# A change to a kernel

A Trainium2 kernel in raw Bass. Each change is traced through the code before it is run; then its result is given, and at the end why.

## The inputs

From the reference program:

~~~python
kernel_name = 'mk_dlrm_tower_d1_rec_r8_9929d6'
~~~

The reference program's inputs, by name, type and shape:

~~~text
dense_ctx: float32 [1024, 16]
ids: int32 [1024, 32]
tbl_0: float32 [12500, 32]
tbl_1: float32 [1250, 32]
tbl_2: float32 [125000, 32]
tbl_3: float32 [12500, 32]
tbl_4: float32 [12500, 32]
tbl_5: float32 [12500, 32]
tbl_6: float32 [1000, 32]
tbl_7: float32 [125000, 32]
tbl_8: float32 [125000, 32]
tbl_9: float32 [12500, 32]
tbl_10: float32 [1000, 32]
tbl_11: float32 [1000, 32]
tbl_12: float32 [1000, 32]
tbl_13: float32 [1000, 32]
tbl_14: float32 [1000, 32]
tbl_15: float32 [1250, 32]
tbl_16: float32 [125000, 32]
tbl_17: float32 [1250, 32]
tbl_18: float32 [1000, 32]
tbl_19: float32 [125000, 32]
tbl_20: float32 [125000, 32]
tbl_21: float32 [125000, 32]
tbl_22: float32 [1000, 32]
tbl_23: float32 [1250, 32]
tbl_24: float32 [1250, 32]
tbl_25: float32 [12500, 32]
tbl_26: float32 [1250, 32]
tbl_27: float32 [1250, 32]
tbl_28: float32 [1000, 32]
tbl_29: float32 [1000, 32]
tbl_30: float32 [1000, 32]
tbl_31: float32 [1250, 32]
W_top1: float32 [145, 512]
b_top1: float32 [512]
W_top2: float32 [512, 256]
b_top2: float32 [256]
W_top3: float32 [256, 1]
L0_rec_W0: float32 [128, 1024]
L0_rec_b0: float32 [128]
L0_rec_W1: float32 [128, 2048]
L0_rec_b1: float32 [128]
L0_rec_W2: float32 [1, 2048]
L0_rec_b2: float32 [1]
~~~

## The kernel

This version passes the check below.

~~~python
from contextlib import ExitStack
import concourse.bass as bass
from concourse import mybir
F32 = mybir.dt.float32
F32R = mybir.dt.float32r
I32 = mybir.dt.int32
ALU = mybir.AluOpType
ACT = mybir.ActivationFunctionType
AX_X = mybir.AxisListType.X
P = 128
BANK = 512
BATCH, FIELDS, DIM = 1024, 32, 32
HID = 64
CHUNK = 1024
ROWS = CHUNK // DIM
CHUNKS = BATCH * DIM // CHUNK
QUADS = P // FIELDS
PART = CHUNK // QUADS
GATHERS = PART // DIM
ROLLS = 4
H_ROLL = 16
UNROLL = 4
PAIR = 2
PAIRS0 = ROLLS // PAIR
PAIRS1 = ROLLS
RING = 3
SPLIT_RING = 2
DENSE = 16
TOP1, TOP2 = 512, 256
M1, M2 = TOP1 // P, TOP2 // P
BATCH_HALVES = BATCH // BANK
def x_shift(quad, b):
    return ROLLS * quad + b
def first0(c):
    return (c - 1) * (PAIRS0 + PAIRS1) + PAIRS0 if not isinstance(c, int) or c > 0 else 0
def first1(c):
    return c * (PAIRS0 + PAIRS1) + PAIRS0 + (0 if is_last(c) else PAIRS0)
def slot0(c):
    return first0(c) % RING if isinstance(c, int) else first0(1) % RING
def slot1(c):
    return first1(c) % RING if isinstance(c, int) else first1(1) % RING
def is_last(c):
    return isinstance(c, int) and c == CHUNKS - 1
def is_first(c):
    return isinstance(c, int) and c == 0
def not_first(c, n=1):
    return not isinstance(c, int) or c >= n
def y_partition(j):
    return FIELDS * j
assert (PAIRS0 + PAIRS1) % RING == 0 and PAIRS1 % SPLIT_RING == 0
def build_tower(nc, gather_ids, row_base, table, w0, w0_swapped, w1_whole, w1_split, w2, b0, b1, b2,
                dense_t, wt1a, wt1b, bt1, wt2, bt2, wt3, out):
    with ExitStack() as ctx:
        def sb(name, shape, dt=F32):
            return ctx.enter_context(nc.sbuf_tensor(name, shape, dt))
        def psum(name, cols):
            return ctx.enter_context(nc.psum_tensor(name, [P, cols], F32))
        def sem(name):
            return ctx.enter_context(nc.semaphore(name))
        eye_dram = nc.dram_tensor("eye_dram", [QUADS * FIELDS], F32).ap()
        x_dram = nc.dram_tensor("x_dram", [CHUNKS, 2, FIELDS, CHUNK], F32).ap()
        w0_sb = sb("w0_sb", [P, ROLLS, P])
        w16_sb = sb("w16_sb", [P, QUADS, P], F32R)
        w1_sb = sb("w1_sb", [P, PAIRS1 * PAIR, P])
        w1_hi = sb("w1_hi", [P, PAIRS1 * PAIR, P], F32R)
        w1_lo = sb("w1_lo", [P, PAIRS1 * PAIR, P], F32R)
        w2_sb = sb("w2_sb", [P, 2, P])
        b0_sb = sb("b0_sb", [P, 1])
        b1_sb = sb("b1_sb", [P, 1])
        b2_sb = sb("b2_sb", [P, 1])
        eye_row = sb("eye_row", [1, QUADS * FIELDS])
        quad_ones = sb("quad_ones", [P, FIELDS])
        wt1a_sb = sb("wt1a_sb", [P, TOP1])
        wt1b_sb = sb("wt1b_sb", [P, TOP1])
        wt2_sb = sb("wt2_sb", [P, M1, TOP2])
        wt3_sb = sb("wt3_sb", [P, M2])
        bt1_sb = sb("bt1_sb", [P, M1])
        bt2_sb = sb("bt2_sb", [P, M2])
        ids_sb = sb("ids_sb", [P, CHUNKS * GATHERS], I32)
        base_sb = sb("base_sb", [P, UNROLL * GATHERS], I32)
        rows_sb = sb("rows_sb", [P, UNROLL * GATHERS], I32)
        table_warm = sb("table_warm", [P, 1])
        gathered = sb("gathered", [P, UNROLL, PART])
        x_part16 = sb("x_part16", [P, 2, PART])
        x_base = sb("x_base", [P, 2, CHUNK])
        x_roll = sb("x_roll", [P, 2, ROLLS, CHUNK])
        h_roll = sb("h_roll", [P, 2, ROLLS, CHUNK])
        raw16 = sb("raw16", [P, PART])
        hi16 = sb("hi16", [P, PART], F32R)
        lo16 = sb("lo16", [P, PART], F32R)
        prod = sb("prod", [P, RING, PAIR, CHUNK])
        raw = sb("raw", [P, PAIR, CHUNK])
        prod_hi = sb("prod_hi", [P, SPLIT_RING, PAIR, CHUNK], F32R)
        prod_lo = sb("prod_lo", [P, SPLIT_RING, PAIR, CHUNK], F32R)
        direct = sb("direct", [P, 2, CHUNK])
        h2 = sb("h2", [P, 2, BANK])
        h2x = sb("h2x", [P, UNROLL, PART])
        z2_sb = sb("z2_sb", [P, PART])
        z2_sum = sb("z2_sum", [P, CHUNKS // UNROLL * (PART // DIM)])
        top_a = sb("top_a", [P, BATCH])
        top_b = sb("top_b", [P, BATCH])
        early = h_roll[:, 1, 0:3, :].rearrange("p a (t n) -> p (a t) n", n=P)
        w0_swap, w16_raw, w16_swap, w16_rest = [early[:, 4 * k:4 * (k + 1), :] for k in range(4)]
        w1_raw = early[:, 16:24, :]
        mlp1 = h_roll[:, 0, :, :]
        mlp1_hi = prod_hi[:, :, :, :].rearrange("p s k n -> p (s k) n")
        mlp1_lo = prod_lo[:, :, :, :].rearrange("p s k n -> p (s k) n")
        wt2_hi = w1_hi[:, :, :].rearrange("p t n -> p (t n)").rearrange("p (k n) -> p k n", n=TOP2)
        wt2_lo = w1_lo[:, :, :].rearrange("p t n -> p (t n)").rearrange("p (k n) -> p k n", n=TOP2)
        mlp2 = x_roll[:, 0, 0:M2, :]
        y_sb = direct[:, 0, 0:BANK]
        z0_ps = psum("z0_ps", CHUNK)
        z1_ps = psum("z1_ps", CHUNK)
        u_ps = psum("u_ps", PART)
        z2_ps = psum("z2_ps", PART)
        mlp_ps = psum("mlp_ps", 2 * BANK)
        mlp_banks = [t[:, k * BANK:(k + 1) * BANK] for t in (z0_ps, mlp_ps, z1_ps) for k in range(2)]
        ids_loaded = sem("ids_loaded")
        rows_made = sem("rows_made")
        gather_done = [sem(f"gather_done{u}") for u in range(UNROLL)]
        x_stored = [sem(f"x_stored{s}") for s in range(2)]
        x_base_loaded = [sem(f"x_base_loaded{s}") for s in range(2)]
        x_part16_loaded = [sem(f"x_part16_loaded{s}") for s in range(2)]
        x_roll_loaded = [[sem(f"x_roll_loaded{s}_{b}") for b in range(ROLLS)] for s in range(2)]
        w0_loaded = sem("w0_loaded")
        w1_loaded = sem("w1_loaded")
        biases_loaded = sem("biases_loaded")
        mlp_loaded = sem("mlp_loaded")
        w16_loaded = sem("w16_loaded")
        w0_ready = sem("w0_ready")
        w16_summed = sem("w16_summed")
        w16_hi_ready = sem("w16_hi_ready")
        w16_rest_ready = sem("w16_rest_ready")
        w16_rest_placed = sem("w16_rest_placed")
        w16_ready = sem("w16_ready")
        w1_hi_ready = sem("w1_hi_ready")
        w1_ready = sem("w1_ready")
        eye_zeroed = sem("eye_zeroed")
        eye_made = sem("eye_made")
        eye_stored = sem("eye_stored")
        ones_ready = sem("ones_ready")
        top_b_zeroed = sem("top_b_zeroed")
        raw16_ready = sem("raw16_ready")
        hi16_ready = sem("hi16_ready")
        lo16_ready = sem("lo16_ready")
        pairs16_used = sem("pairs16_used")
        first_tile_ready = sem("first_tile_ready")
        prod_ready = sem("prod_ready")
        prod_used = sem("prod_used")
        raw_ready = sem("raw_ready")
        hi_ready = sem("hi_ready")
        lo_ready = sem("lo_ready")
        split_used = sem("split_used")
        u_done = sem("u_done")
        z2_done = sem("z2_done")
        h1_ready = sem("h1_ready")
        h1_rolled = [[sem(f"h1_rolled{s}_{a}") for a in range(1, ROLLS)] for s in range(2)]
        direct0_ready = sem("direct0_ready")
        direct1_ready = sem("direct1_ready")
        h2_ready = sem("h2_ready")
        h2x_ready = sem("h2x_ready")
        direct_summed = sem("direct_summed")
        z2_relu = sem("z2_relu")
        z2_summed = sem("z2_summed")
        z2_row = [sem(f"z2_row{j}") for j in range(BATCH_HALVES)]
        mlp_done = sem("mlp_done")
        mlp_relu = sem("mlp_relu")
        mlp1_rounded = sem("mlp1_rounded")
        mlp1_split = sem("mlp1_split")
        wt2_hi_ready = sem("wt2_hi_ready")
        wt2_ready = sem("wt2_ready")
        y_ready = [sem(f"y_ready{j}") for j in range(BATCH_HALVES)]
        y_stored = sem("y_stored")
        def wait(eng, s, value):
            if not isinstance(value, int) or value > 0:
                eng.wait_ge(s, value)
        def settled(eng, value):
            return value if isinstance(value, int) else eng.snap(eng.to_reg(value))
        def over_chunks(eng, step):
            groups = CHUNKS // UNROLL
            for u in range(UNROLL):
                step(u, u, 0)
            with eng.Fori(1, groups - 1) as group:
                for u in range(UNROLL):
                    step(group * UNROLL + u, u, group)
            for u in range(UNROLL):
                step((groups - 1) * UNROLL + u, u, groups - 1)
        def row_of_z2(eng, j, u):
            groups = CHUNKS // UNROLL // BATCH_HALVES
            rows = PART // DIM
            sums = slice(j * groups * rows, (j + 1) * groups * rows)
            row = top_b[0:1, u * BATCH // UNROLL:(u + 1) * BATCH // UNROLL].rearrange("p (q g) -> p q g", q=QUADS)
            eng.dma_start(row[:, :, sums], z2_sum[FIELDS * u:FIELDS * u + QUADS, sums]).then_inc(z2_row[j], 16)
        def half_batch(top, j):
            cols = BATCH // (UNROLL * QUADS) // BATCH_HALVES
            return top.rearrange("p (a g) -> p a g", a=UNROLL * QUADS)[:, :, j * cols:(j + 1) * cols]
        block = ctx.enter_context(nc.Block())
        @block.gpsimd
        def _(pool):
            nc.gpsimd.memset(eye_row[:, :], 0.0).then_inc(eye_zeroed, 1)
            pool.wait_ge(eye_zeroed, 1)
            nc.gpsimd.memset(eye_row[:, 0:(QUADS - 1) * (FIELDS + 1) + 1:FIELDS + 1], 1.0).then_inc(eye_made, 1)
            pool.wait_ge(ids_loaded, 32)
            def gather_group(group):
                cols = UNROLL * GATHERS
                made = settled(pool, group + 1)
                freed = [0 if isinstance(group, int) else settled(pool, (group - 1) * UNROLL + u + 1)
                         for u in range(UNROLL)]
                for u in range(UNROLL):
                    wait(pool, gather_done[u], 16 * GATHERS * group)
                nc.gpsimd.tensor_tensor(rows_sb[:, :], ids_sb[:, bass.ds(group * cols, cols)], base_sb[:, :],
                                        ALU.add).then_inc(rows_made, 1)
                pool.wait_ge(ids_loaded, 32)
                pool.wait_ge(rows_made, made)
                for u in range(UNROLL):
                    pool.wait_ge(ids_loaded, 32)
                    wait(pool, h2x_ready, freed[u])
                    for g in range(GATHERS):
                        col = u * GATHERS + g
                        nc.gpsimd.indirect_dma_start(
                            gathered[:, u, g * DIM:(g + 1) * DIM], None, table,
                            bass.IndirectOffsetOnAxis(ap=rows_sb[:, col:col + 1], axis=0),
                        ).then_inc(gather_done[u], 16)
            gather_group(0)
            with pool.Fori(1, CHUNKS // UNROLL) as group:
                gather_group(group)
        @block.sync
        def _(sp):
            def store_x(c, u, group):
                at = c * (2 * FIELDS * CHUNK)
                sp.wait_ge(gather_done[u], (group + 1) * (16 * GATHERS))
                for copy in range(2):
                    to = bass.AP(x_dram.tensor, at + copy * (FIELDS * CHUNK),
                                 [[CHUNK, FIELDS], [PART, QUADS], [1, PART]])
                    sp.dma_start(to, gathered[:, u, :]).then_inc(x_stored[u % 2], 16)
            def load_x(c, u):
                s = u % 2
                at = c * (2 * FIELDS * CHUNK)
                reuses = not_first(c, 2)
                stored = settled(sp, 16 * (c - s + 2))
                if reuses:
                    before = settled(sp, c - 1)
                    products0_before = settled(sp, first0(c - 2) + PAIRS0)
                    products1_before = [settled(sp, first1(c - 2) + b + 1) for b in range(ROLLS)]
                sp.wait_ge(x_stored[s], stored)
                if reuses:
                    sp.wait_ge(prod_ready, products0_before)
                sp.dma_start(x_base[:, s, :], bass.AP(x_dram.tensor, at, [[CHUNK, FIELDS], [0, QUADS], [1, CHUNK]])
                             ).then_inc(x_base_loaded[s], 16)
                for b in range(ROLLS):
                    if reuses:
                        sp.wait_ge(prod_ready, products1_before[b])
                        if b == 0 and is_first(c - 2):
                            sp.wait_ge(raw_ready, 1)
                    src = bass.AP(x_dram.tensor, at + x_shift(0, b) * CHUNK,
                                  [[CHUNK, FIELDS], [x_shift(1, 0) * CHUNK, QUADS], [1, CHUNK]])
                    sp.dma_start(x_roll[:, s, b, :], src).then_inc(x_roll_loaded[s][b], 16)
                if reuses:
                    sp.wait_ge(raw16_ready, before)
                sp.dma_start(x_part16[:, s, :], bass.AP(x_dram.tensor, at + FIELDS // 2 * CHUNK,
                                                        [[CHUNK, FIELDS], [PART, QUADS], [1, PART]])
                             ).then_inc(x_part16_loaded[s], 16)
            def step(c, u, group):
                store_x(c, u, group)
                load_x(c, u)
            sp.dma_start(ids_sb[:, :], gather_ids).then_inc(ids_loaded, 16)
            sp.wait_ge(eye_made, 1)
            sp.dma_start(eye_dram.rearrange("(o n) -> o n", o=1), eye_row[:, :]).then_inc(eye_stored, 16)
            sp.wait_ge(eye_stored, 16)
            sp.dma_start(quad_ones[:, :], bass.AP(eye_dram.tensor, 0, [[0, FIELDS], [FIELDS, QUADS], [1, FIELDS]])
                         ).then_inc(ones_ready, 16)
            over_chunks(sp, step)
            sp.wait_ge(top_b_zeroed, 1)
            for j in range(BATCH_HALVES):
                sp.wait_ge(z2_summed, CHUNKS // UNROLL // BATCH_HALVES * (j + 1))
                for u in range(UNROLL):
                    if j < BATCH_HALVES - 1 or u % 2 == 1:
                        row_of_z2(sp, j, u)
        @block.vector
        def _(dve):
            nc.vector.memset(top_b[:, :], 0.0).then_inc(top_b_zeroed, 1)
            dve.wait_ge(w0_loaded, 32)
            nc.vector.tensor_tensor(w0_sb[:, :, :], w0_sb[:, :, :], w0_swap, ALU.add).then_inc(w0_ready, 1)
            dve.wait_ge(w16_loaded, 32)
            nc.vector.tensor_tensor(w16_raw, w16_raw, w16_swap, ALU.add).then_inc(w16_summed, 1)
            dve.wait_ge(w16_summed, 1)
            nc.vector.tensor_copy(w16_sb[:, :, :], w16_raw).then_inc(w16_hi_ready, 1)
            dve.wait_ge(w16_hi_ready, 1)
            nc.vector.tensor_tensor(w16_rest, w16_raw, w16_sb[:, :, :], ALU.subtract).then_inc(w16_rest_ready, 1)
            def twice(ap):
                return ap.unsqueeze(1).to_broadcast([P, PAIR, CHUNK])
            def whole(n, slot, in0, in1):
                wait(dve, prod_used, n - RING + 1)
                nc.vector.tensor_tensor(prod[:, slot % RING, :, :], in0, in1, ALU.mult).then_inc(prod_ready, 1)
            def products0(c, u, group):
                s = u % 2
                dve.wait_ge(x_base_loaded[s], (c - s + 2) * 8)
                if is_first(c):
                    dve.wait_ge(x_roll_loaded[s][0], 16)
                    nc.vector.tensor_tensor(prod[:, 0, 0, :], x_base[:, s, :], x_roll[:, s, 0, :], ALU.mult
                                            ).then_inc(first_tile_ready, 1)
                    dve.wait_ge(x_roll_loaded[s][1], 16)
                    nc.vector.tensor_tensor(prod[:, 0, 1, :], x_base[:, s, :], x_roll[:, s, 1, :], ALU.mult
                                            ).then_inc(prod_ready, 1)
                for k in range(1 if is_first(c) else 0, PAIRS0):
                    for b in range(k * PAIR, (k + 1) * PAIR):
                        dve.wait_ge(x_roll_loaded[s][b], (c - s + 2) * 8)
                    whole(first0(c) + k, slot0(c) + k, twice(x_base[:, s, :]), x_roll[:, s, k * PAIR:(k + 1) * PAIR, :])
                dve.wait_ge(gather_done[u], (group + 1) * (16 * GATHERS))
                dve.wait_ge(x_part16_loaded[s], (c - s + 2) * 8)
                wait(dve, lo16_ready, c)
                nc.vector.tensor_tensor(raw16[:, :], gathered[:, u, :], x_part16[:, s, :], ALU.mult
                                        ).then_inc(raw16_ready, 1)
            def split_rest16(c):
                dve.wait_ge(hi16_ready, c + 1)
                wait(dve, pairs16_used, c)
                nc.vector.tensor_tensor(lo16[:, :], raw16[:, :], hi16[:, :], ALU.subtract).then_inc(lo16_ready, 1)
            def split_product(c, u, b):
                s = u % 2
                if b == 0:
                    for a in range(PAIR, ROLLS):
                        dve.wait_ge(h1_rolled[s][a - 1], (c - s + 2) * 16)
                wait(dve, lo_ready, c * PAIRS1 + b)
                nc.vector.tensor_tensor(raw[:, :, :], h_roll[:, s, PAIR:2 * PAIR, :], twice(x_roll[:, s, b, :]),
                                        ALU.mult).then_inc(raw_ready, 1)
            def split_rest(c, b):
                dve.wait_ge(hi_ready, c * PAIRS1 + b + 1)
                slot = b % SPLIT_RING
                nc.vector.tensor_tensor(prod_lo[:, slot, :, :], raw[:, :, :], prod_hi[:, slot, :, :], ALU.subtract
                                        ).then_inc(lo_ready, 1)
            def layer2(c, u, group):
                dve.wait_ge(u_done, c + 1)
                wait(dve, z2_done, group)
                nc.vector.tensor_tensor(h2x[:, u, :], u_ps[:, :], gathered[:, u, :], ALU.mult).then_inc(h2x_ready, 1)
            def sum_direct(c, u, group):
                dve.wait_ge(direct0_ready, c + 1)
                dve.wait_ge(direct1_ready, c + 1)
                rows = PART // DIM
                sums = top_a[:, u * BATCH // UNROLL:(u + 1) * BATCH // UNROLL].rearrange("p (q g) -> p q g", q=QUADS)
                nc.vector.tensor_reduce(sums[:, :, bass.ds(group * rows, rows)],
                                        direct[:, u % 2, :].rearrange("p (q r d) -> p q r d", q=QUADS, d=DIM),
                                        AX_X, ALU.add).then_inc(direct_summed, 1)
            def sum_z2(group):
                dve.wait_ge(z2_relu, group + 1)
                cols = PART // DIM
                nc.vector.tensor_reduce(z2_sum[:, bass.ds(group * cols, cols)],
                                        z2_sb[:, :].rearrange("p (r d) -> p r d", d=DIM),
                                        AX_X, ALU.add).then_inc(z2_summed, 1)
            def step(c, u, group):
                s = u % 2
                if not is_last(c):
                    products0(c + 1, (u + 1) % UNROLL, group if u < UNROLL - 1 else group + 1)
                dve.wait_ge(h1_ready, 2 * (c + 1))
                dve.wait_ge(h1_rolled[s][0], (c - s + 2) * 16)
                for b in range(ROLLS):
                    split_last = b == 0 and is_first(c)
                    if not split_last:
                        split_product(c, u, b)
                    if b == 0 and not is_last(c):
                        split_rest16(c + 1)
                    whole(first1(c) + b, slot1(c) + b, h_roll[:, s, 0:PAIR, :], twice(x_roll[:, s, b, :]))
                    if split_last:
                        split_product(c, u, b)
                    if b == 1 and not_first(c):
                        sum_direct(c - 1, (u - 1) % UNROLL, group if u else group - 1)
                    split_rest(c, b)
                    if b == 1 and not_first(c):
                        layer2(c - 1, (u - 1) % UNROLL, group if u else group - 1)
                    if b == 3 and u == 1 and not_first(c, UNROLL):
                        sum_z2(group - 1)
            dve.wait_ge(w16_rest_placed, 16)
            nc.vector.tensor_copy(w16_sb[:, :, :], w16_raw).then_inc(w16_ready, 1)
            products0(0, 0, 0)
            split_rest16(0)
            dve.wait_ge(w1_loaded, 48)
            nc.vector.tensor_copy(w1_hi[:, :, :], w1_raw).then_inc(w1_hi_ready, 1)
            dve.wait_ge(w1_hi_ready, 1)
            nc.vector.tensor_tensor(w1_lo[:, :, :], w1_raw, w1_hi[:, :, :], ALU.subtract).then_inc(w1_ready, 1)
            over_chunks(dve, step)
            layer2(CHUNKS - 1, UNROLL - 1, CHUNKS // UNROLL - 1)
            sum_direct(CHUNKS - 1, UNROLL - 1, CHUNKS // UNROLL - 1)
            sum_z2(CHUNKS // UNROLL - 1)
            dve.wait_ge(mlp_loaded, 16 * 7)
            dve.wait_ge(split_used, CHUNKS * PAIRS1)
            nc.vector.tensor_copy(wt2_hi, wt2_sb[:, :, :]).then_inc(wt2_hi_ready, 1)
            dve.wait_ge(wt2_hi_ready, 1)
            nc.vector.tensor_tensor(wt2_lo, wt2_sb[:, :, :], wt2_hi, ALU.subtract).then_inc(wt2_ready, 1)
            for n in range(BATCH_HALVES * M1):
                j, m = divmod(n, M1)
                cols = slice(j * BANK, (j + 1) * BANK)
                dve.wait_ge(mlp1_rounded, n + 1)
                nc.vector.tensor_tensor(mlp1_lo[:, m, cols], mlp1[:, m, cols], mlp1_hi[:, m, cols], ALU.subtract
                                        ).then_inc(mlp1_split, 1)
            n = BATCH_HALVES * (M1 + M2) + 1
            dve.wait_ge(mlp_done, n + 1)
            p = y_partition(1)
            nc.vector.tensor_copy(y_sb[p:p + 1, :], mlp_banks[n % len(mlp_banks)][p:p + 1, :]).then_inc(y_ready[1], 1)
        @block.tensor
        def _(pe):
            def mm(*args, **kw):
                return nc.tensor.matmul(*args, **kw)
            def over_banks(ps, weights, tile, start=False, stop=False):
                for j in range(CHUNK // BANK):
                    cols = slice(j * BANK, (j + 1) * BANK)
                    last = mm(ps[:, cols], weights, tile[:, cols], start=start, stop=stop)
                return last
            def whole(ps, n, slot, weights, start=False, stop=False):
                first = isinstance(n, int) and n == 0
                pe.wait_ge(first_tile_ready if first else prod_ready, 1 if first else n + 1)
                over_banks(ps, weights[:, 0, :], prod[:, slot % RING, 0, :], start=start)
                if first:
                    pe.wait_ge(prod_ready, 1)
                return over_banks(ps, weights[:, 1, :], prod[:, slot % RING, 1, :], stop=stop).then_inc(prod_used, 1)
            def split(ps, c, b, stop=False):
                pe.wait_ge(lo_ready, c * PAIRS1 + b + 1)
                slot = b % SPLIT_RING
                for k in range(PAIR):
                    t = b * PAIR + k
                    over_banks(ps, w1_hi[:, t, :], prod_hi[:, slot, k, :])
                    over_banks(ps, w1_hi[:, t, :], prod_lo[:, slot, k, :])
                    last = over_banks(ps, w1_lo[:, t, :], prod_hi[:, slot, k, :], stop=stop and k == PAIR - 1)
                return last.then_inc(split_used, 1)
            def layer0(c, u):
                wait(pe, h1_ready, 2 * c)
                wait(pe, direct0_ready, c)
                for k in range(PAIRS0):
                    whole(z0_ps, first0(c) + k, slot0(c) + k, w0_sb[:, k * PAIR:(k + 1) * PAIR, :], start=k == 0)
            def layer0_pairs16(c):
                pe.wait_ge(lo16_ready, c + 1)
                for q in range(QUADS):
                    cols = slice(q * PART, (q + 1) * PART)
                    mm(z0_ps[:, cols], w16_sb[:, q, :], hi16[:, :], start=False, stop=False)
                    last = mm(z0_ps[:, cols], w16_sb[:, q, :], lo16[:, :], start=False,
                              stop=(q + 1) * PART % BANK == 0)
                last.then_inc(pairs16_used, 1)
            def layer2_u(c, u):
                pe.wait_ge(h2_ready, 2 * (c + 1))
                wait(pe, h2x_ready, c)
                for t in range(2):
                    last = mm(u_ps[:, :], w2_sb[:, t, :], h2[:, u % 2, t * PART:(t + 1) * PART],
                              start=t == 0, stop=t == 1)
                last.then_inc(u_done, 1)
            def layer2_sum(h2x_count, z2_relu_count):
                pe.wait_ge(h2x_ready, h2x_count)
                wait(pe, z2_relu, z2_relu_count)
                for u in range(UNROLL):
                    last = mm(z2_ps[FIELDS * u:FIELDS * (u + 1), :], quad_ones[:, :], h2x[:, u, :],
                              start=True, stop=True)
                last.then_inc(z2_done, 1)
            def step(c, u, group):
                if not is_last(c):
                    layer0(c + 1, (u + 1) % UNROLL)
                    layer0_pairs16(c + 1)
                wait(pe, h2_ready, 2 * c)
                wait(pe, direct1_ready, c)
                for b in range(ROLLS):
                    whole(z1_ps, first1(c) + b, slot1(c) + b, w1_sb[:, b * PAIR:(b + 1) * PAIR, :], start=b == 0)
                    split(z1_ps, c, b, stop=b == ROLLS - 1)
                    if b == 0 and not_first(c):
                        layer2_u(c - 1, (u - 1) % UNROLL)
                    if b == 2 and u == 0 and not_first(c):
                        layer2_sum(c, group - 1)
            pe.wait_ge(w0_ready, 1)
            layer0(0, 0)
            pe.wait_ge(w16_ready, 1)
            layer0_pairs16(0)
            pe.wait_ge(w1_ready, 1)
            pe.wait_ge(ones_ready, 16)
            over_chunks(pe, step)
            banks = len(mlp_banks)
            def free_bank(n):
                wait(pe, mlp_relu, n - banks + 1)
                return mlp_banks[n % banks]
            def top1_a(n):
                j, m = divmod(n, M1)
                mm(free_bank(n), wt1a_sb[:, m * P:(m + 1) * P], half_batch(top_a[:, :], j),
                   start=True, stop=False)
            def top1_b(n):
                j, m = divmod(n, M1)
                mm(mlp_banks[n % banks], wt1b_sb[:, m * P:(m + 1) * P], half_batch(top_b[:, :], j),
                   start=False, stop=True).then_inc(mlp_done, 1)
            pe.wait_ge(mlp_loaded, 16 * 7)
            pe.wait_ge(direct0_ready, CHUNKS)
            pe.wait_ge(h1_ready, 2 * CHUNKS)
            pe.wait_ge(direct_summed, CHUNKS // BATCH_HALVES)
            pe.wait_ge(z2_row[0], 16 * UNROLL)
            for n in range(M1):
                if n == 1:
                    layer2_u(CHUNKS - 1, UNROLL - 1)
                if n == M1 - 1:
                    layer2_sum(CHUNKS, CHUNKS // UNROLL - 1)
                top1_a(n)
                top1_b(n)
            pe.wait_ge(h2_ready, 2 * CHUNKS)
            pe.wait_ge(direct_summed, CHUNKS)
            for n in range(M1, 2 * M1):
                top1_a(n)
            pe.wait_ge(z2_row[1], 16 * UNROLL)
            for n in range(M1, 2 * M1):
                top1_b(n)
            n = BATCH_HALVES * M1
            pe.wait_ge(wt2_ready, 1)
            for j in range(BATCH_HALVES):
                cols = slice(j * BANK, (j + 1) * BANK)
                for m in range(M2):
                    to = free_bank(n)
                    outs = slice(m * P, (m + 1) * P)
                    for k in range(M1):
                        pe.wait_ge(mlp1_split, j * M1 + k + 1)
                        mm(to, wt2_hi[:, k, outs], mlp1_hi[:, k, cols], start=k == 0, stop=False)
                        mm(to, wt2_hi[:, k, outs], mlp1_lo[:, k, cols], start=False, stop=False)
                        last = mm(to, wt2_lo[:, k, outs], mlp1_hi[:, k, cols], start=False, stop=k == M1 - 1)
                    last.then_inc(mlp_done, 1)
                    n += 1
            to = [free_bank(n + j) for j in range(BATCH_HALVES)]
            for k in range(M2):
                pe.wait_ge(mlp_relu, BATCH_HALVES * M1 + (BATCH_HALVES - 1) * M2 + k + 1)
                for j in range(BATCH_HALVES):
                    p = y_partition(j)
                    last = mm(to[j][p:p + 1, :], wt3_sb[:, k:k + 1], mlp2[:, k, j * BANK:(j + 1) * BANK],
                              start=k == 0, stop=k == M2 - 1)
                    if k == M2 - 1:
                        last.then_inc(mlp_done, 1)
        @block.scalar
        def _(act):
            act.dma_start(base_sb[:, :], row_base).then_inc(ids_loaded, 16)
            act.dma_start(b0_sb[:, :], b0).then_inc(biases_loaded, 16)
            act.dma_start(w0_sb[:, :, :], w0[:, 0:ROLLS, :]).then_inc(w0_loaded, 16)
            act.dma_start(w0_swap, w0_swapped[:, 0:ROLLS, :]).then_inc(w0_loaded, 16)
            act.dma_start(w16_raw, w0[:, ROLLS:, :]).then_inc(w16_loaded, 16)
            act.dma_start(w16_swap, w0_swapped[:, ROLLS:, :]).then_inc(w16_loaded, 16)
            act.dma_start(b1_sb[:, :], b1).then_inc(biases_loaded, 16)
            act.dma_start(b2_sb[:, :], b2).then_inc(biases_loaded, 16)
            act.dma_start(w1_raw, w1_split).then_inc(w1_loaded, 16)
            act.dma_start(w1_sb[:, :, :], w1_whole).then_inc(w1_loaded, 16)
            act.dma_start(w2_sb[:, :, :], w2).then_inc(w1_loaded, 16)
            act.dma_start(wt1a_sb[:, :], wt1a).then_inc(mlp_loaded, 16)
            act.dma_start(wt1b_sb[:, :], wt1b).then_inc(mlp_loaded, 16)
            act.dma_start(wt2_sb[:, :, :], wt2).then_inc(mlp_loaded, 16)
            act.dma_start(wt3_sb[:, :], wt3).then_inc(mlp_loaded, 16)
            act.dma_start(bt1_sb[:, :], bt1).then_inc(mlp_loaded, 16)
            act.dma_start(bt2_sb[:, :], bt2).then_inc(mlp_loaded, 16)
            act.wait_ge(top_b_zeroed, 1)
            act.dma_start(top_b[1:1 + DENSE, :], dense_t).then_inc(mlp_loaded, 16)
            def relu0(c, u):
                s = u % 2
                act.wait_ge(pairs16_used, c + 1)
                if not_first(c, 2):
                    act.wait_ge(prod_ready, first1(c - 2) + PAIRS1)
                for half in range(2):
                    nc.scalar.activation(h_roll[half * HID:(half + 1) * HID, s, 0, :], z0_ps[0:HID, :], ACT.Relu,
                                         bias=b0_sb[0:HID, :]).then_inc(h1_ready, 1)
                wait(act, direct_summed, c - 1)
                nc.scalar.activation(direct[0:HID, s, :], z0_ps[HID:P, :], ACT.Relu,
                                     bias=b0_sb[HID:P, :]).then_inc(direct0_ready, 1)
                act.wait_ge(h1_ready, 2 * (c + 1))
                for a in range(1, ROLLS):
                    r = H_ROLL * a
                    act.dma_start(h_roll[0:P - r, s, a, :], h_roll[r:P, s, 0, :]).then_inc(h1_rolled[s][a - 1], 16)
                    act.dma_start(h_roll[P - r:P, s, a, :], h_roll[0:r, s, 0, :]).then_inc(h1_rolled[s][a - 1], 16)
            def relu1(c, u):
                s = u % 2
                act.wait_ge(split_used, (c + 1) * PAIRS1)
                wait(act, u_done, c - 1)
                for half in range(2):
                    nc.scalar.activation(h2[half * HID:(half + 1) * HID, s, :],
                                         z1_ps[0:HID, half * BANK:(half + 1) * BANK], ACT.Relu,
                                         bias=b1_sb[0:HID, :]).then_inc(h2_ready, 1)
                nc.scalar.activation(direct[HID:P, s, :], z1_ps[HID:P, :], ACT.Relu,
                                     bias=b1_sb[HID:P, :]).then_inc(direct1_ready, 1)
            def relu2(done, summed):
                act.wait_ge(z2_done, done)
                wait(act, z2_summed, summed)
                nc.scalar.activation(z2_sb[:, :], z2_ps[:, :], ACT.Relu, bias=b2_sb[:, :]).then_inc(z2_relu, 1)
            def round_products(c, b):
                act.wait_ge(raw_ready, c * PAIRS1 + b + 1)
                wait(act, split_used, c * PAIRS1 + b + 1 - SPLIT_RING)
                nc.scalar.copy(prod_hi[:, b % SPLIT_RING, :, :], raw[:, :, :]).then_inc(hi_ready, 1)
            def round_pairs16(c):
                act.wait_ge(raw16_ready, c + 1)
                wait(act, pairs16_used, c)
                nc.scalar.copy(hi16[:, :], raw16[:, :]).then_inc(hi16_ready, 1)
            def step(c, u, group):
                if not is_last(c):
                    round_pairs16(c + 1)
                round_products(c, 0)
                if not_first(c):
                    relu1(c - 1, (u - 1) % UNROLL)
                round_products(c, 1)
                if not is_last(c):
                    relu0(c + 1, (u + 1) % UNROLL)
                round_products(c, 2)
                round_products(c, 3)
                if u == 0 and not_first(c):
                    relu2(group, group - 1)
            act.wait_ge(biases_loaded, 48)
            nc.scalar.activation(table_warm[:, :], b0_sb[:, :], ACT.Relu)
            act.wait_ge(w16_rest_ready, 1)
            act.dma_start(w16_raw[P // 2:P, :, :], w16_rest[P // 2:P, :, :]).then_inc(w16_rest_placed, 16)
            round_pairs16(0)
            relu0(0, 0)
            over_chunks(act, step)
            relu1(CHUNKS - 1, UNROLL - 1)
            def relu_mlp(n, to, bias):
                act.wait_ge(mlp_done, n + 1)
                nc.scalar.activation(to, mlp_banks[n % len(mlp_banks)], ACT.Relu, bias=bias).then_inc(mlp_relu, 1)
            act.wait_ge(mlp_loaded, 16 * 7)
            act.wait_ge(prod_ready, first1(CHUNKS - 1) + PAIRS1)
            def round_mlp1(n):
                j, m = divmod(n, M1)
                cols = slice(j * BANK, (j + 1) * BANK)
                act.wait_ge(mlp_relu, n + 1)
                nc.scalar.copy(mlp1_hi[:, m, cols], mlp1[:, m, cols]).then_inc(mlp1_rounded, 1)
            act.wait_ge(split_used, CHUNKS * PAIRS1)
            for n in range(BATCH_HALVES * M1):
                if n == M1 // 2:
                    relu2(CHUNKS // UNROLL, CHUNKS // UNROLL - 1)
                j, m = divmod(n, M1)
                relu_mlp(n, mlp1[:, m, j * BANK:(j + 1) * BANK], bt1_sb[:, m:m + 1])
                if n == M1 // 2:
                    act.wait_ge(z2_summed, CHUNKS // UNROLL)
                    for u in range(0, UNROLL, 2):
                        row_of_z2(act, BATCH_HALVES - 1, u)
                if n > 0:
                    round_mlp1(n - 1)
            round_mlp1(BATCH_HALVES * M1 - 1)
            for j in range(BATCH_HALVES):
                for m in range(M2):
                    n = BATCH_HALVES * M1 + j * M2 + m
                    relu_mlp(n, mlp2[:, m, j * BANK:(j + 1) * BANK], bt2_sb[:, m:m + 1])
            n = BATCH_HALVES * (M1 + M2)
            act.wait_ge(mlp_done, n + 1)
            nc.scalar.copy(y_sb[0:1, :], mlp_banks[n % len(mlp_banks)][0:1, :]).then_inc(y_ready[0], 1)
            for j in range(BATCH_HALVES):
                act.wait_ge(y_ready[j], 1)
                p = y_partition(j)
                act.dma_start(half_batch(out.rearrange("b o -> o b"), j),
                              y_sb[p:p + 1, :].rearrange("p (a g) -> p a g", a=UNROLL * QUADS)).then_inc(y_stored, 16)
            act.wait_ge(y_stored, 16 * BATCH_HALVES)
def lay_out(inputs):
    import numpy as np
    a = {k: np.asarray(v) for k, v in inputs.items()}
    tables = [a[f"tbl_{f}"] for f in range(FIELDS)]
    first_row = np.cumsum([0] + [t.shape[0] for t in tables[:-1]]).astype(np.int32)
    r = np.arange(P)
    i, quad = r // QUADS, r % QUADS
    arrays = {"table": np.concatenate(tables, axis=0)}
    arrays["gather_ids"] = a["ids"].reshape(UNROLL, QUADS, CHUNKS // UNROLL, GATHERS, FIELDS).transpose(4, 1, 2, 0, 3).reshape(P, -1)
    arrays["row_base"] = np.repeat(first_row[i][:, None], UNROLL * GATHERS, axis=1)
    w0 = a["L0_rec_W0"].reshape(P, FIELDS, FIELDS)
    w0_tiles = np.zeros((P, ROLLS + QUADS, P), w0.dtype)
    w0_swapped = np.zeros_like(w0_tiles)
    for b in range(ROLLS):
        j = (i + x_shift(quad, b)) % FIELDS
        w0_tiles[:, b, :] = w0[:, i, j].T
        keep = r[i != j]
        w0_swapped[keep, b, :] = w0[:, j[keep], i[keep]].T
    low = np.arange(FIELDS // 2)
    for q in range(QUADS):
        for rows in (QUADS * low + q, QUADS * (low + FIELDS // 2) + q):
            w0_tiles[rows, ROLLS + q, :] = w0[:, low, low + FIELDS // 2].T
            w0_swapped[rows, ROLLS + q, :] = w0[:, low + FIELDS // 2, low].T
    arrays["w0"], arrays["w0_swapped"] = w0_tiles, w0_swapped
    w1 = a["L0_rec_W1"].reshape(P, HID, FIELDS)
    for name, copies in (("w1_whole", range(0, PAIR)), ("w1_split", range(PAIR, ROLLS))):
        arrays[name] = np.stack([w1[:, (r + H_ROLL * k) % HID, (i + x_shift(quad, b)) % FIELDS].T
                                 for b in range(ROLLS) for k in copies], axis=1)
    w2 = a["L0_rec_W2"].reshape(HID, FIELDS)
    w2_tiles = np.zeros((P, 2, P), w2.dtype)
    for q in range(QUADS):
        half, t = divmod(q, 2)
        w2_tiles[half * HID:(half + 1) * HID, t, q::QUADS] = w2
    arrays["w2"] = w2_tiles
    arrays["b0"], arrays["b1"] = a["L0_rec_b0"][:, None], a["L0_rec_b1"][:, None]
    arrays["b2"] = np.repeat(a["L0_rec_b2"][:, None], P, axis=0)
    arrays["dense_t"] = a["dense_ctx"].T
    arrays["wt1a"] = a["W_top1"][:P]
    arrays["wt1b"] = np.pad(a["W_top1"][P:], ((0, P - 1 - DENSE), (0, 0)))
    arrays["bt1"] = a["b_top1"].reshape(M1, P).T
    arrays["wt2"] = a["W_top2"].reshape(M1, P, TOP2).transpose(1, 0, 2)
    arrays["bt2"] = a["b_top2"].reshape(M2, P).T
    arrays["wt3"] = a["W_top3"].reshape(M2, P).T
    return {k: np.ascontiguousarray(v) for k, v in arrays.items()}
_ORDER = ["gather_ids", "row_base", "table", "w0", "w0_swapped", "w1_whole", "w1_split", "w2", "b0", "b1", "b2",
          "dense_t", "wt1a", "wt1b", "bt1", "wt2", "bt2", "wt3"]
def kernel(**inputs):
    import numpy as _np
    import concourse.bacc as _bacc
    from concourse import mybir as _mybir
    from concourse.bass_utils import run_bass_kernel_spmd as _run
    nc = _bacc.Bacc("TRN2", target_bir_lowering=False, num_devices=1)
    laid = lay_out(inputs)
    arrays, args = {}, []
    for name in _ORDER:
        arrays[f"in_{name}"] = laid[name]
        args.append(nc.dram_tensor(f"in_{name}", laid[name].shape, _mybir.dt.from_np(laid[name].dtype),
                                   kind="ExternalInput").ap())
    out = nc.dram_tensor("out_y", (BATCH, 1), _mybir.dt.from_np(_np.dtype("float32")), kind="ExternalOutput").ap()
    build_tower(nc, *args, out)
    r = _run(nc, [arrays], core_ids=[0])
    return r.results[0]["out_y"]
~~~

## The check

Each version is built for the chip and then run in the instruction-level simulator with its race detector on. The run must end, and the outputs must be finite and agree with the reference within bounds. A version can fail by a data race, a semaphore race, a deadlock, NaN or inf, wrong values, a read of memory that it has not written, or a refusal by the build. The simulator fills memory that was never written with NaN and refuses most reads of bytes that still belong to an earlier tile.

## Change 1, to the kernel above

~~~diff
--- before.py
+++ after.py
@@ -142,6 +142,7 @@
         top_b_zeroed = sem("top_b_zeroed")
         raw16_ready = sem("raw16_ready")
         hi16_ready = sem("hi16_ready")
+        minus16_ready = sem("minus16_ready")
         lo16_ready = sem("lo16_ready")
         pairs16_used = sem("pairs16_used")
         first_tile_ready = sem("first_tile_ready")
@@ -201,29 +202,41 @@
             pool.wait_ge(eye_zeroed, 1)
             nc.gpsimd.memset(eye_row[:, 0:(QUADS - 1) * (FIELDS + 1) + 1:FIELDS + 1], 1.0).then_inc(eye_made, 1)
             pool.wait_ge(ids_loaded, 32)
-            def gather_group(group):
+            def make_rows(group):
                 cols = UNROLL * GATHERS
-                made = settled(pool, group + 1)
-                freed = [0 if isinstance(group, int) else settled(pool, (group - 1) * UNROLL + u + 1)
-                         for u in range(UNROLL)]
                 for u in range(UNROLL):
                     wait(pool, gather_done[u], 16 * GATHERS * group)
                 nc.gpsimd.tensor_tensor(rows_sb[:, :], ids_sb[:, bass.ds(group * cols, cols)], base_sb[:, :],
                                         ALU.add).then_inc(rows_made, 1)
+            def gather(u, made, freed):
                 pool.wait_ge(ids_loaded, 32)
                 pool.wait_ge(rows_made, made)
+                wait(pool, h2x_ready, freed)
+                for g in range(GATHERS):
+                    col = u * GATHERS + g
+                    nc.gpsimd.indirect_dma_start(
+                        gathered[:, u, g * DIM:(g + 1) * DIM], None, table,
+                        bass.IndirectOffsetOnAxis(ap=rows_sb[:, col:col + 1], axis=0),
+                    ).then_inc(gather_done[u], 16)
+            def add_raw16(rounded):
+                pool.wait_ge(ids_loaded, 32)
+                pool.wait_ge(minus16_ready, rounded)
+                nc.gpsimd.dma_start(lo16[:, :], raw16[:, :], accum_op=ALU.add).then_inc(lo16_ready, 16)
+            make_rows(0)
+            for u in range(UNROLL):
+                gather(u, 1, 0)
+            for c in range(2):
+                add_raw16(c + 1)
+            with pool.Fori(0, CHUNKS // UNROLL - 1) as group:
+                freed = [settled(pool, group * UNROLL + u + 1) for u in range(UNROLL)]
+                rounded = [settled(pool, group * UNROLL + u + 3) for u in range(UNROLL)]
+                made = settled(pool, group + 2)
+                make_rows(group + 1)
                 for u in range(UNROLL):
-                    pool.wait_ge(ids_loaded, 32)
-                    wait(pool, h2x_ready, freed[u])
-                    for g in range(GATHERS):
-                        col = u * GATHERS + g
-                        nc.gpsimd.indirect_dma_start(
-                            gathered[:, u, g * DIM:(g + 1) * DIM], None, table,
-                            bass.IndirectOffsetOnAxis(ap=rows_sb[:, col:col + 1], axis=0),
-                        ).then_inc(gather_done[u], 16)
-            gather_group(0)
-            with pool.Fori(1, CHUNKS // UNROLL) as group:
-                gather_group(group)
+                    add_raw16(rounded[u])
+                    gather(u, made, freed[u])
+            for c in range(CHUNKS - 2, CHUNKS):
+                add_raw16(c + 1)
         @block.sync
         def _(sp):
             def store_x(c, u, group):
@@ -308,13 +321,9 @@
                     whole(first0(c) + k, slot0(c) + k, twice(x_base[:, s, :]), x_roll[:, s, k * PAIR:(k + 1) * PAIR, :])
                 dve.wait_ge(gather_done[u], (group + 1) * (16 * GATHERS))
                 dve.wait_ge(x_part16_loaded[s], (c - s + 2) * 8)
-                wait(dve, lo16_ready, c)
+                wait(dve, lo16_ready, 16 * c)
                 nc.vector.tensor_tensor(raw16[:, :], gathered[:, u, :], x_part16[:, s, :], ALU.mult
                                         ).then_inc(raw16_ready, 1)
-            def split_rest16(c):
-                dve.wait_ge(hi16_ready, c + 1)
-                wait(dve, pairs16_used, c)
-                nc.vector.tensor_tensor(lo16[:, :], raw16[:, :], hi16[:, :], ALU.subtract).then_inc(lo16_ready, 1)
             def split_product(c, u, b):
                 s = u % 2
                 if b == 0:
@@ -356,8 +365,6 @@
                     split_last = b == 0 and is_first(c)
                     if not split_last:
                         split_product(c, u, b)
-                    if b == 0 and not is_last(c):
-                        split_rest16(c + 1)
                     whole(first1(c) + b, slot1(c) + b, h_roll[:, s, 0:PAIR, :], twice(x_roll[:, s, b, :]))
                     if split_last:
                         split_product(c, u, b)
@@ -371,7 +378,6 @@
             dve.wait_ge(w16_rest_placed, 16)
             nc.vector.tensor_copy(w16_sb[:, :, :], w16_raw).then_inc(w16_ready, 1)
             products0(0, 0, 0)
-            split_rest16(0)
             dve.wait_ge(w1_loaded, 48)
             nc.vector.tensor_copy(w1_hi[:, :, :], w1_raw).then_inc(w1_hi_ready, 1)
             dve.wait_ge(w1_hi_ready, 1)
@@ -426,7 +432,8 @@
                 for k in range(PAIRS0):
                     whole(z0_ps, first0(c) + k, slot0(c) + k, w0_sb[:, k * PAIR:(k + 1) * PAIR, :], start=k == 0)
             def layer0_pairs16(c):
-                pe.wait_ge(lo16_ready, c + 1)
+                pe.wait_ge(hi16_ready, c + 1)
+                pe.wait_ge(lo16_ready, 16 * (c + 1))
                 for q in range(QUADS):
                     cols = slice(q * PART, (q + 1) * PART)
                     mm(z0_ps[:, cols], w16_sb[:, q, :], hi16[:, :], start=False, stop=False)
@@ -580,6 +587,7 @@
                 act.wait_ge(raw16_ready, c + 1)
                 wait(act, pairs16_used, c)
                 nc.scalar.copy(hi16[:, :], raw16[:, :]).then_inc(hi16_ready, 1)
+                nc.scalar.mul(lo16[:, :], raw16[:, :], -1.0).then_inc(minus16_ready, 1)
             def step(c, u, group):
                 if not is_last(c):
                     round_pairs16(c + 1)
~~~

### Trace

1. The hunks, in order.
- A new semaphore, `minus16_ready`.
- Pool: `gather_group` becomes `make_rows`, `gather` and `add_raw16`. The last is an accumulating DMA that reads `raw16` and updates `lo16`, with `lo16_ready` +16. The loop is now `Fori(0, 7)` and works on group+1, with chunk adds 0–1 before it and 30–31 after it.
- DVE `products0`: the wait on `lo16_ready` goes from `c` to `16*c`.
- DVE: `split_rest16` and its two calls go, with the waits on `hi16_ready` c+1 and `pairs16_used` c.
- PE `layer0_pairs16`: waits on `hi16_ready` c+1 and `lo16_ready` 16(c+1).
- ACT `round_pairs16`: a second instruction, `nc.scalar.mul(lo16, raw16, -1.0)`, with `minus16_ready` +1.

2. Value of `lo16`. The old value was raw16 − hi16 with hi16 = r(raw16), r being the F32R rounding. `lo16` is F32R too, so the `mul` leaves r(−raw16). Is this −hi16? Both are ScalarE writes from the same F32 source to the same dtype, and rounding to nearest is symmetric in sign, so yes. The DMA adds raw16, giving raw16 − hi16, the old residue. Had the output kept all bits, hi16 would equal raw16 and the residue 0, still consistent with the pair sum.

3. Legality of the DMA. The source is F32 and the destination F32R, so it casts, and it accumulates. The Trainium skill's DMA page ties both accumulate and cast to the GpSimd queue, and says an F32R destination always casts; `nc.gpsimd.dma_start` is that queue. Whether one DMA may do both, and whether the builder takes F32R there, the Trainium skill does not say; this remains a build risk. Shapes are both [128, 256], all in SBUF; 128 rows of 1 KiB are far from any descriptor limit. The destination names each element once.

4. `lo16` accesses for chunk c. ACT waits `pairs16_used` c before `copy` and `mul`, so PE has finished reading the previous `hi16` and `lo16`. PE had waited `lo16_ready` 16c, so the previous DMA had landed too. The new DMA waits `minus16_ready` c+1, hence the base is written. PE waits 16(c+1), the full count. The DMA page warns that other accesses to accumulated bytes must wait for the semaphore; they do.

5. `lo16_ready` as a shared DMA semaphore. Can DMA c+1 start while DMA c is in flight? DMA c+1 needs `minus16_ready` c+2, set by a `mul` that waited `pairs16_used` c+1, set by PE after `lo16_ready` 16(c+1). Only one is ever in flight, so 16(c+1) has one meaning. Final count: 16·32 = 512, and 32 adds are issued (step 8). No semaphore race.

6. `raw16` overwritten by DVE. Chunk c waits `lo16_ready` 16c, so the DMA's read of chunk c−1 is complete, and so is the `mul` that preceded it. Is the ACT `copy` that reads the same `raw16` into `hi16` complete? The old chain passed through `hi16_ready` on DVE, now removed.
For c ≥ 2, take products0(c): whole waits `prod_used` up to 6(c−1)+1. For c = 2 that is 7, the use of product 6 = first1(0)+2, after PE's `layer0_pairs16(1)`, which waited `hi16_ready` 2. This is explicit.
For c = 1: first0(1) = 2, and waits reach only `prod_used` 1, in `layer0(0)`, before `layer0_pairs16(0)`. There the order rests on `copy` preceding `mul` on ACT. The Trainium skill calls ScalarE's queue strict FIFO, with one element per cycle throughput in order; a completed `mul` follows a completed read by `copy`. The printed code gives the same kind of evidence on DVE: `load_x` overwrites `x_roll[:, s, b]` after only `prod_ready` of `whole`, though the earlier `split_product` also reads it, and adds `raw_ready` only where `split_last` reverses the two. Later completion thus stands for the earlier read. Closed, as a narrower margin than the rest.

7. Other things the removed DVE waits guarded. `pairs16_used` c guarded `lo16`'s rewrite; ACT now holds that wait. `hi16` is written by ACT under the same wait. `h_roll` and the `early` area: relu0(1) waits `pairs16_used` 2, reached on PE after `w1_ready` and `w16_ready`, unchanged. PE needs `hi16` visible: it waits `hi16_ready` c+1 explicitly. Nothing else lost a wait.

8. Pool loop counts. CHUNKS = 32, groups = 8, GATHERS = 8, so `gather_done` rises by 128 per group.
- Before: `make_rows(0)` (waits of 0 skipped), gathers 0–3 with `made` 1, adds 0, 1.
- group 0: `make_rows(1)` waits 128, ids columns 32–63, `made` 2; `rounded` 3,4,5,6 means chunks 2–5; `freed` 1–4, gathers 4–7.
- group 3: `made` 5, `rounded` 15–18 for chunks 14–17, `freed` 13–16 for gathers 16–19.
- group 6: `made` 8, chunks 26–29, `freed` 25–28, gathers 28–31, ids columns 224–255, the last of 256.
- After: chunks 30, 31 wait 31, 32. All 32 adds occur once; the old `freed` for group 7 was also 25–28.
`rows_sb` is rewritten only after all its gathers are done, and read after `rows_made`.

9. Does Pool's new order deadlock? The repeating pair is add c, then gather c+2. Add c needs raw16(c), made in DVE step c−1 from gather c, issued two pairs earlier. Gather c+2 needs `h2x_ready` c−1, i.e. layer2(c−2), also in DVE step c−1 at b == 1. That step needs `u_done` c−1 from PE step c−1, whose `layer0_pairs16(c)` needs add c: already issued. It does not need add c+1, which belongs to step c. So gather c+2 cannot hold back what releases it.
First trip: add 2 needs DVE step 1, which needs add 1 (`lo16_ready` 32) and gather 2; gather 4 then waits `h2x_ready` 1, made in step 1. Fine.
Group edge: `make_rows(2)` waits gathers 4–7 before add 6. Gather 7 came after add 5 and needs `h2x_ready` 4, layer2(3) in step 4; step 4 needs raw16(5), add 5, and no add 6. Fine.
Tail: adds 30, 31 need steps 29, 30, with gathers 30, 31 already issued.

10. ACT order. Step c begins with `round_pairs16(c+1)`, waiting raw16(c+1) from the start of DVE step c and `pairs16_used` c+1 from PE step c−1. Later relu0(c+1) waits `pairs16_used` c+2, which needs add c+1; Pool reaches it after gather c+2, released in step c−1. DVE's products0(c+1) waits 16(c+1), add c. No cycle.

11. `gathered` slots: DVE's `raw16` read and `layer2` read precede `h2x_ready`, which still gates each gather. SP's reuse of `x_part16` still waits `raw16_ready`. Pool now snaps 9 values per trip against 5; SP snaps about as many per chunk and more per trip. The extra semaphore is small against the 256 on the core, of which some are reserved, by rough count.

12. Weighing: no order, count or value fault was found. The riskiest new access is the accumulate of `raw16` into `lo16`; `pool.wait_ge(minus16_ready, rounded)` and `pe.wait_ge(lo16_ready, 16 * (c + 1))` close it on both sides. What remains is a build refusal over accumulate with an F32R destination, then the FIFO reliance at chunk 1. The forecast is a pass.

Verdict before the run: it passes the check (chance of passing: 74 in 100).

### Result

The version passed the check. It also gave the right result on a Trainium2 chip.

## Why change 1 passed

A near version failed with a data race:

~~~text
RaceCondition: Single-core race (core 0)
WRITE(raw16) without proper synchronization with prior op READ(raw16) which is Activation instruction #22, but this WRITE is only synchronized with Activation instructions through #21.
Prior Instruction I-3038 : ACT TensorCopy out=[dt.float32r@hi16_set:[[256, 128], [1, 256]]] in=[dt.float32@raw16_set:[[256, 128], [1, 256]]]  update:S[hi16_ready]++1
Current Instruction I-818 : DVE TensorTensor wait:S[lo16_ready]>=16 out=[dt.float32@raw16_set:[[256, 128], [1, 256]]] in=[dt.float32@gathered_set+256:[[1024, 128], [1, 256]], dt.float32@x_part16_set+256:[[512, 128], [1, 256]]] op=AluOpType.mult  update:S[raw16_ready]++1
~~~

From that version to this one:

~~~diff
--- before.py
+++ after.py
@@ -587,6 +587,6 @@
                 act.wait_ge(raw16_ready, c + 1)
                 wait(act, pairs16_used, c)
+                nc.scalar.copy(hi16[:, :], raw16[:, :]).then_inc(hi16_ready, 1)
                 nc.scalar.mul(lo16[:, :], raw16[:, :], -1.0).then_inc(minus16_ready, 1)
-                nc.scalar.copy(hi16[:, :], raw16[:, :]).then_inc(hi16_ready, 1)
             def step(c, u, group):
                 if not is_last(c):
~~~

The weakest place is the reuse of `raw16` at chunk 1. With `split_rest16` gone, DVE no longer waits for `hi16_ready`. At c = 1 the `prod_used` waits reach only 1, which PE posts in `layer0(0)`, before `layer0_pairs16(0)`. All that protects ACT's reads of `raw16` is `wait(dve, lo16_ready, 16 * c)`.

That wait reaches the DMA, which waited `minus16_ready` 1, posted by the `mul`. It covers the `copy` into `hi16` only because `nc.scalar.copy(hi16[:, :], raw16[:, :])` stands before the `mul` on ACT.

The near version puts the `copy` last, and its message names this pair. The DVE TensorTensor waits `S[lo16_ready]>=16` and reads `gathered_set+256` and `x_part16_set+256`, so it is c = 1. It is synchronized through Activation #21, by position the `mul`, while the TensorCopy into `hi16` is #22.

The rule comes from the message: a wait on an ACT compute instruction covers that one and the ACT compute before it, not the next. The Trainium skill's strict FIFO for ScalarE agrees. From c = 2, `prod_used` 7 follows `layer0_pairs16(1)`, which waited `hi16_ready` 2. `lo16` itself has one accumulate in flight at a time, held by `minus16_ready`, `lo16_ready` and `pairs16_used`.

The trace in hindsight. The forecast was right. Step 6 decided it: it found that only c = 1 lacks an explicit wait for the `copy`, and that "`copy` preceding `mul` on ACT" carries the order. The near version's message fails at exactly that chunk and pair. Recounting the loop trips, the 512 total, the `prod_used` values and the Pool cycle gives the same numbers. Step 3 left open whether the accumulating DMA may write F32R; the build, the simulator and the chip run settle that it works here. Step 2 assumed sign-symmetric rounding in ScalarE writes, which the right result supports without proving. Step 11's register and semaphore room was a rough count; the build settles it.

To carry over. When a consumer's wait on one of two same-engine compute readers is removed, check that the remaining chain starts from the later reader, or from compute after it, in that engine's program order. Test the first trips, where ring waits do not yet cover the gap.
